# A change to a kernel

A Trainium2 kernel in raw Bass. Each change is traced through the code before it is run; then its result is given, and at the end why.

## The inputs

The reference program's inputs, by name, type and shape:

~~~text
x: float32 [6250, 128]
src: int32 [106250]
dst: int32 [106250]
edge_weight: float32 [106250]
edge_weight1: float32 [106250, 1]
L0_gnn_Wl: float32 [128, 128]
L0_gnn_bl: float32 [128]
L0_gnn_Wr: float32 [128, 128]
L0_gnn_br: float32 [128]
L0_gnn_We: float32 [1, 128]
L0_gnn_att: float32 [128]
L0_gnn_bias_out: float32 [128]
L0_gnn_bn_gamma: float32 [128]
L0_gnn_bn_beta: float32 [128]
L1_gnn_msg_w: float32 [256, 128]
L1_gnn_msg_b: float32 [128]
L1_gnn_msg_g: float32 [128]
L1_gnn_msg_beta: float32 [128]
L1_gnn_upd_w: float32 [256, 128]
L1_gnn_upd_b: float32 [128]
L1_gnn_upd_g: float32 [128]
L1_gnn_upd_beta: float32 [128]
L1_gnn_gate_w: float32 [128, 1]
L1_gnn_gate_b: float32 [1]
~~~

## The kernel

This version passes the check below. Parts that the changes do not touch are left out, as marked.

~~~python
from contextlib import ExitStack
import concourse.bass as bass
from concourse import mybir
F32 = mybir.dt.float32
I32 = mybir.dt.int32
I16 = mybir.dt.int16
BF16 = mybir.dt.bfloat16
ALU = mybir.AluOpType
ACT = mybir.ActivationFunctionType
AX_X = mybir.AxisListType.X
P = 128
N = 6250
D = 128
E = 106250
PP = 125
NT = 50
GT = 4
GROUPS = [(t, min(t + GT, NT)) for t in range(0, NT, GT)]
NG = len(GROUPS)
SLOT_GROUPS = [len(range(u, NG, 3)) for u in range(3)]
QT = 10
NQ = NT // QT
PIECES = [(0, 4), (4, 16), (16, 28), (28, 40), (40, NT)]
# ... lines 24 to 44 left out
def gnn_layers(nc, a, out):
    with ExitStack() as ctx:
# ... lines 47 to 66 left out
        node_x = sb("node_x", [PP, NT, D])
        node_h = sb("node_h", [PP, NT, D])
        feat_all = sb("feat_all", [P, NT * D])
        feat_h = feat_all[:, 0:NT * PP].rearrange("p (t n) -> p t n", n=PP)
        gated_beta = feat_all[0:PP, :].rearrange("p (t f) -> p t f", f=D)
        cnt = sb("cnt", [PP, NT])
# ... lines 73 to 80 left out
        b_lr = sb("b_lr", [P, 2 * D])
# ... lines 82 to 88 left out
        msg_w = sb("msg_w", [P, 2, D])
        msg_wc = sb("msg_wc", [P, 2 * D])
        msg_b = sb("msg_b", [P, 2 * D])
# ... lines 92 to 99 left out
        wmean = sb("wmean", [P, 4])
        umean = sb("umean", [P, 4])
        stats = sb("stats", [PP, NT, 6])
        ln_a = sb("ln_a", [PP, NT])
        ln_b = sb("ln_b", [PP, NT])
        rstd = sb("rstd", [PP, NT])
        nmr = sb("nmr", [PP, NT])
        gate = sb("gate", [PP, NT])
        rest = sb("rest", [PP, NT])
        factor = sb("factor", [PP, NT])
# ... lines 110 to 115 left out
        bn_st = sb("bn_st", [P, NT // 2, 6])
# ... lines 117 to 136 left out
        zrow = sb("zrow", [P, QT, SW])
# ... lines 138 to 185 left out
        st_all = take(NT * SW).rearrange("p (t s) -> p t s", s=SW)
        at[0] = dense
        msum = take(NT * D).rearrange("p (t f) -> p t f", f=D)
# ... lines 189 to 204 left out
        s_wa = sem("s_wa")
        s_wb = sem("s_wb")
# ... lines 207 to 228 left out
        s_centred = sem("s_centred")
# ... lines 230 to 275 left out
        class MessagePairs(Pairs):
            def __init__(self, n):
# ... lines 278 to 283 left out
                self.rstd = sem(f"rstd_{n}")
# ... lines 285 to 316 left out
        def ge(eng, s, v):
            if type(v) is not int or v > 0:
# ... lines 319 to 328 left out
        def node_cols(table, p0, p1, t0, t1):
            return table[0:N, :].rearrange("(p t) f -> p t f", t=NT)[p0:p1, t0:t1, :]
# ... lines 331 to 335 left out
        def value(eng, ap, top):
            settle(eng)
            return nc.values_load(ap, engines=[eng.engine], min_val=0, max_val=top,
                                  skip_runtime_bounds_check_because="the list is built within these bounds")
# ... lines 340 to 362 left out
        def there(k, lag, end):
            if end is not None:
                return end - lag < 0
            return type(k) is not int or k - lag >= 0
        fields = [a["src"], a["dst"], a["edge_weight"], a["edge_weight1"].rearrange("e a -> (e a)")]
        def load_field(eng, f):
            to = raw if f < 2 else raw.bitcast(F32)
            v = fields[f]
            for c0, c1 in CHUNK_ROWS:
                eng.dma_start(to[c0:c1, f, :], v[c0 * CH:c1 * CH].rearrange("(c e) -> c e", e=CH)).then_inc(s_edges[f], 16)
            eng.dma_start(to[FULL_CH:FULL_CH + 1, f, 0:REST_E], row_of(v[FULL_CH * CH:E])).then_inc(s_edges[f], 16)
        first_weights = [
            (w_lr[:, 0:D], a["L0_gnn_Wl"]), (w_lr[:, D:2 * D], a["L0_gnn_Wr"]),
            (b_lr[:, 0:D], row_of(a["L0_gnn_bl"]).to_broadcast([P, D])),
            (b_lr[:, D:2 * D], row_of(a["L0_gnn_br"]).to_broadcast([P, D])),
        ]
# ... lines 379 to 384 stand in the diff
            (msg_b[:, D:2 * D], row_of(a["L1_gnn_msg_b"]).to_broadcast([P, D])),
            (msg_g[:, :], row_of(a["L1_gnn_msg_g"]).to_broadcast([P, D])),
            (msg_beta[:, :], row_of(a["L1_gnn_msg_beta"]).to_broadcast([P, D])),
            (upd_w[:, 0:D], a["L1_gnn_upd_w"][0:D, :]), (upd_m[:, :], a["L1_gnn_upd_w"][D:2 * D, :]),
            (upd_w[:, D:D + 1], a["L1_gnn_gate_w"]),
            (upd_b[:, :], row_of(a["L1_gnn_upd_b"]).to_broadcast([P, D])),
            (gate_b[:, :], row_of(a["L1_gnn_gate_b"]).to_broadcast([P, 1])),
# ... lines 392 to 398 stand in the diff
            for q in range(NQ):
                for p0, p1 in NODE_ROWS:
                    sp.dma_start(node_x[p0:p1, q * QT:(q + 1) * QT, :],
                                 node_cols(a["x"], p0, p1, q * QT, (q + 1) * QT)).then_inc(s_x[q], 16)
            sp.wait_ge(s_padded, 1)
            for f in (0, 2, 3):
                load_field(sp, f)
            def store_rows(n, g):
                t0, t1 = GROUPS[g]
                sp.wait_ge(s_row, n * NGX + g + 1)
                for p0, p1 in NODE_ROWS:
# ... lines 410 to 414 left out
            def pair_of(k):
                settle(sp)
                _, (c, b) = nc.values_load_multi_w_load_instructions(
                    pair_list[bass.ds(k, 1), 0:2], engines=[sp.engine], min_val=0, max_val=N,
                    skip_runtime_bounds_check_because="the list is built within these bounds")
# ... lines 420 to 436 left out
            def feed(n, s):
                back = 2 - n
                def slot(k, u, end):
                    v = u % 2
                    w = (u - back) % 2
                    if n == 0 and type(k) is int and k == 2:
# ... lines 443 to 479 left out
                firsts = []
                for k in range(2):
                    c, b = pair_of(k)
                    firsts.append((c, b))
                    load_dst(s, k, k, c)
                return firsts
            def first_windows(n, s, firsts):
                for u in range(3):
                    sp.wait_ge(s_dst_out[u], 32 * (n + 1) * SLOT_GROUPS[u])
                for k, (c, b) in enumerate(firsts):
# ... lines 490 to 496 stand in the diff
            blocks = block_count(sp)
            last = pair_count(sp)
            sp.wait_ge(s_list, 16)
            sp.wait_ge(s_dpout, 32)
            firsts = []
            for k in range(2):
                c, b = pair_of(k)
                load_dst(gat, k, k, c)
                if k == 0:
                    for u in range(3):
# ... lines 507 to 522 left out
            for q in range(NQ):
                sp.dma_start(state0[:, :].rearrange("(p t) f -> p t f", p=P)[:, q * QT:(q + 1) * QT, :],
# ... lines 525 to 538 left out
            sp.dma_start(factor_rows[0:N, :].rearrange("(p t) a -> p (t a)", t=NT), factor[:, :]).then_inc(s_fac_out, 16)
# ... lines 540 to 562 left out
        def _(pool):
# ... lines 564 to 589 left out
            def gather_pair(n, s, k, u):
                pool.wait_ge(s.rec[u], turns(s, k, u, U, 16, last))
                table = (a["x"], x1_rows)[n] if type(k) is int and k == 0 else src_table[n]
                for b, (t0, t1) in enumerate(BLK):
                    if type(k) is not int or k >= U:
# ... lines 595 to 614 left out
            for to, v in other_weights:
                pool.dma_start(to, v).then_inc(s_wb, 16)
# ... lines 617 to 630 left out
            def first_slot(k, u, end):
                if type(k) is not int or k > 0:
# ... lines 633 to 636 left out
            for q in range(NQ):
                pool.dma_start(state1[:, :].rearrange("(p t) f -> p t f", p=P)[:, q * QT:(q + 1) * QT, :],
                               zrow[:, :, 0:D]).then_inc(s_zero1, 16)
            pool.wait_ge(s_x1_out, NG * 32)
            def second_slot(k, u, end):
                if type(k) is int and k == 1:
# ... lines 643 to 659 left out
                i = nc.tensor.matmul(rows_ps[g % 2][0:PP, t - t0, :], feat_h[:, t, :], weights[:, :], start=True, stop=True)
            i.then_inc(s_proj, 1)
        def spread_chunks(pe):
            pe.wait_ge(s_cstat, 1)
            for q in range(2):
                i = nc.tensor.matmul(banks[7][:, q * P:q * P + NCH], cstat[0:NCH, q:q + 1].to_broadcast([NCH, P]),
                                     ident[0:NCH, 0:NCH], start=True, stop=True)
            i.then_inc(s_crow, 1)
        def tables(pe, n, weights):
            turn_rows(pe, n, 0)
            for g in range(NG):
# ... lines 671 to 677 stand in the diff
        def raw_group(n, b):
            return n * NGX + NG + b
        def raw_turn(pe, n, b):
            t0, t1 = BLK[b]
            pe.wait_ge(s_norm, raw_group(n, b) + 1)
            for t in range(t0, t1):
                j = t - t0
                i = nc.tensor.transpose(raw_bank[b][:, j * P:(j + 1) * P], xg[:, 0, t * P:(t + 1) * P], ident[:, :])
            i.then_inc(s_tr, 1)
        def raw_project(pe, n, b, weights):
            t0, t1 = BLK[b]
# ... lines 689 to 694 left out
        def _(pe):
            pe.wait_ge(s_ident, 1)
            pe.wait_ge(s_wa, NWA * 16)
            tables(pe, 0, w_lr)
# ... lines 699 to 702 left out
            def gat_message(k, u, b):
# ... lines 704 to 714 left out
                if type(k) is int and k == 0:
# ... lines 716 to 791 left out
            pe.wait_ge(s_centred, 1)
            tables(pe, 1, msg_wc)
            msg_bank = banks[0:4]
            def msg_message(k, u, b):
# ... lines 796 to 803 left out
                if type(k) is int and k == 0:
# ... lines 805 to 831 left out
            def msg_slot(k, u, end):
                for b in range(NB):
                    if there(k, 0, end):
                        msg_message(k, u, b)
                    lagged(msg_sums, k, u, b, 3, end)
                    if end == -2 and b < 2:
                        own_in_bank(2 + b)
            def update_own(g):
                t0, t1 = GROUPS[g]
                pe.wait_ge(s_row, NGX + NG)
                ge(pe, s_zh, g - 1)
                for t in range(t0, t1):
                    i = nc.tensor.matmul(rows_ps[g % 2][0:PP, t - t0, 0:D + 1], feat_h[:, t, :], upd_w[:, :], start=True, stop=True)
                i.then_inc(s_u, 1)
            pe.wait_ge(s_wb, NWB * 16)
            pe.wait_ge(s_centred, 2)
            for g in range(NG):
                update_own(g)
                if g in RAW_TURN:
                    raw_turn(pe, 1, RAW_TURN.index(g))
                if g in RAW_PROJECT:
                    raw_project(pe, 1, RAW_PROJECT.index(g), msg_wc)
            pe.wait_ge(s_zh, NG)
            all_pairs(pe, msg_slot, last, 1)
            pe.wait_ge(msg.sq, (last + U) * NB)
            for g in (0, 1):
                own_in_bank(g)
            pe.wait_ge(msg.state, last + U)
            for g in (4, 5):
# ... lines 861 to 869 left out
                t0, t1 = GROUPS[g]
                pe.wait_ge(s_mt, g + 1)
                for t in range(t0, t1):
                    i = nc.tensor.matmul(z_bank(g)[:, t - t0, :], mt[:, g % 2, t - t0, 0:PP], upd_m[:, :],
                                         start=False, stop=(t == t1 - 1), skip_group_check=True)
                i.then_inc(s_u, 1)
            turn_msg(0)
            for g in range(NG):
                if g + 1 < NG:
                    turn_msg(g + 1)
                if g >= NZ:
# ... lines 881 to 887 stand in the diff
            return PART0[n] + len(PARTS[n])
        def part_of(n, g):
            return next(h for h, (t0, t1) in enumerate(PARTS[n]) if GROUPS[g][1] <= t1)
        OUT_PARTS = [(g, min(g + 2, NG)) for g in range(0, NG, 2)]
        def out_part(g):
            return g // 2
        def part_cols(p):
            g0, g1 = OUT_PARTS[p]
            return GROUPS[g0][0], GROUPS[g1 - 1][1]
        SCALED_ACT = [g for g in range(NG) if g % 2 == 1]
        def t_end(g):
            return GROUPS[g][1]
        FIRST = next(g for g in range(NG) if GROUPS[g][1] == HALVES[0][1]) + 1
        @block.scalar
        def _(act):
            for to, v in first_weights:
                act.dma_start(to, v).then_inc(s_wa, 16)
            act.wait_ge(s_padded, 1)
            load_field(act, 1)
            def deviations(n, h):
                t0, t1 = PARTS[n][h]
                act.wait_ge(s_var, PART0[n] + h + 1)
                nc.scalar.activation(ln_b[:, t0:t1], ln_a[:, t0:t1], ACT.Sqrt, bias=eps_col[0:PP, :]).then_inc(s_sqrt, 1)
# ... lines 911 to 914 left out
            def norm_rows(n, g):
                t0, t1 = GROUPS[g]
                act.wait_ge(s_norm_scale, PART0[n] + part_of(n, g) + 1)
                for t in range(t0, t1):
                    i = nc.scalar.activation(node_h[:, t, :], node_x[:, t, :], ACT.Identity, bias=nmr[:, t:t + 1],
                                             scale=rstd[:, t:t + 1])
                i.then_inc(s_norm, 1)
            def weights_part(h):
                if h == 0:
                    act.wait_ge(s_padrow, 3)
                    act.wait_ge(s_edges[3], 48)
                    v = raw[0:NCH + 1, 3, :].bitcast(F32).rearrange("c (p t) -> c t p", t=T)
                else:
                    act.wait_ge(s_ewp, 2)
                    v = ewl[0:NCH + 1, :].rearrange("c (t p) -> c t p", t=T)
                nc.scalar.activation(ewp[0:NCH + 1, h, :].rearrange("c (t p) -> c t p", t=T), v, ACT.Copy).then_inc(s_ewp, 1)
            def destinations():
# ... lines 932 to 937 stand in the diff
                for g in range(ahead):
                    norm_rows(n, g)
                if n == 1:
# ... lines 941 to 948 stand in the diff
                act.wait_ge(s_var, raw_part(n) + 1)
                nc.scalar.activation(raw_b[:, :], raw_a[:, :], ACT.Sqrt, bias=eps_col[:, :]).then_inc(s_sqrt, 1)
            def raw_norm(n, b):
                act.wait_ge(s_norm_scale, raw_part(n) + 1)
                for t in range(*BLK[b]):
                    rows_t = xg[:, 0, t * P:(t + 1) * P]
                    i = nc.scalar.activation(rows_t, rows_t, ACT.Identity, bias=raw_nmr[:, t:t + 1], scale=raw_rstd[:, t:t + 1])
                i.then_inc(s_norm, 1)
            def raw_features(n, b):
                t0, t1 = BLK[b]
                cols = slice(0, (t1 - t0) * P)
# ... lines 960 to 1018 left out
                ge(act, s.state, k)
                nc.scalar.activation(eshift[0:W, :], shift[0:W, :], ACT.Exp).then_inc(s.esh, 1)
            def gat_slot(k, u, end):
                for b in range(NB):
                    if there(k, 0, end):
                        gat_low(k, u, b)
                    if b == 2 and there(k, 2, end):
                        gat_shift(k - 2, (u - 2) % U)
                    lagged(gat_prob, k, u, b, 6, end)
                    if b == 0 and there(k, -1, end):
                        split_high(gat, k + 1, (u + 1) % U)
# ... lines 1030 to 1035 stand in the diff
            def gelu(g):
                t0, t1 = GROUPS[g]
# ... lines 1038 to 1043 stand in the diff
            nc.scalar.activation(bn_s[:, 0:1], bn_mv[:, 1:2], ACT.Sqrt, bias=eps_col[:, :]).then_inc(s_bn_std, 1)
            act.wait_ge(s_scale, 2)
            for g, (t0, t1) in enumerate(GROUPS):
                nc.scalar.activation(feat_y[:, t0:t1, :], feat_y[:, t0:t1, :], ACT.Identity,
                                     bias=bn_s[:, 3:4], scale=bn_s[:, 2:3]).then_inc(s_ys, 1)
            tables_of(1)
            msg_bank = banks[0:4]
            def msg_squares(k, u, b):
                s, c = msg, b % 2
                t0, t1 = BLK[b]
                act.wait_ge(s.hg, nth(k, b) + 1)
# ... lines 1055 to 1069 left out
            def gated_offset(t):
                i = nc.scalar.activation(gated_beta[:, t, :], upd_beta[0:PP, :], ACT.Copy, scale=gate[:, t:t + 1])
                if t == NT - 1:
                    i.then_inc(s_scaled, 1)
            def msg_slot(k, u, end):
                for b in range(NB):
# ... lines 1076 to 1082 left out
                    if end in BETA_PAIRS:
                        n = BETA_PAIRS.index(end) * NB + b
                        for t in range(n * NT // 12, (n + 1) * NT // 12):
# ... lines 1086 to 1092 left out
            for g in range(NG):
                gate_of(g)
                if g in RAW_NORM:
                    raw_norm(1, RAW_NORM.index(g))
                if g in RAW_FEATURES:
                    raw_features(1, RAW_FEATURES.index(g))
# ... lines 1099 to 1106 left out
            def out_squares(g):
# ... lines 1108 to 1110 left out
                for t in range(t0, t1):
                    i = nc.scalar.activation(out_sq[:, t - t0, :], z_bank(g)[:, t - t0, :], ACT.Square, accum_out=ln_a[:, t:t + 1])
                i.then_inc(s_squares, 1)
            def out_root(p):
                t0, t1 = part_cols(p)
                act.wait_ge(s_squares, OUT_PARTS[p][1])
                nc.scalar.activation(ln_b[:, t0:t1], ln_a[:, t0:t1], ACT.Sqrt, bias=eps_col[0:PP, :], scale=1.0 / D).then_inc(s_sqrt, 1)
            def scale_out(g):
# ... lines 1119 to 1121 left out
                for t in range(t0, t1):
                    i = nc.scalar.activation(msum[0:PP, t, :], msum[0:PP, t, :], ACT.Copy, scale=nmr[:, t:t + 1])
# ... lines 1124 to 1131 left out
                    scale_out(g - 2)
                if g + 2 < NG:
                    msg_features(g + 2)
            for g in (NG - 2, NG - 1):
                if g in SCALED_ACT:
                    scale_out(g)
        @block.vector
        def _(dve):
            chain = [0]
            def link(i):
                chain[0] += 1
# ... lines 1143 to 1153 stand in the diff
                link(dve.scalar_tensor_tensor(out=la, in0=lb, scalar=D / 4.0, in1=la, op0=ALU.mult, op1=ALU.add))
# ... lines 1155 to 1160 stand in the diff
            def row_stats(rows_of, t):
                dve.bn_stats(stats[:, t, :], rows_of[:, t, :]).then_inc(s_stats, 1)
            def add_bias(n, g, bias):
                t0, t1 = GROUPS[g]
                nt = t1 - t0
                if n == 0 and g == 0:
                    dve.wait_ge(s_wa, NWA * 16)
                dve.wait_ge(s_proj, n * NGX + g + 1)
                ge(dve, s_src_out[g % 3], 32 * (n * SLOT_GROUPS[g % 3] + g // 3))
                ge(dve, s_dst_out[g % 3], 32 * (n * SLOT_GROUPS[g % 3] + g // 3))
                for h in range(2):
                    f = slice(h * D, (h + 1) * D)
                    i = dve.tensor_tensor(rows[0:PP, g % 3, h, 0:nt, :], rows_ps[g % 2][0:PP, 0:nt, f],
                                          bias[0:PP, f].unsqueeze(1).to_broadcast([PP, nt, D]), ALU.add)
                i.then_inc(s_row, 1)
            def raw_scale(n, s):
# ... lines 1177 to 1180 left out
                dve.wait_ge(s_stats, STAT0[n] + NT + T)
                me, mo, ve, vo = (raw_stats[:, :, i] for i in (1, 4, 2, 5))
                dve.tensor_tensor(raw_a[:, :], ve, vo, ALU.add)
                link(dve.tensor_tensor(raw_b[:, :], me, mo, ALU.subtract))
                link(dve.tensor_tensor(raw_b[:, :], raw_b[:, :], raw_b[:, :], ALU.mult))
                link(dve.scalar_tensor_tensor(out=raw_a[:, :], in0=raw_b[:, :], scalar=D / 4.0, in1=raw_a[:, :], op0=ALU.mult, op1=ALU.add))
                link(dve.tensor_scalar(raw_a[:, :], raw_a[:, :], 1.0 / D, None, ALU.mult))
                dve.tensor_tensor(raw_nmr[:, :], me, mo, ALU.add)
                dve.drain().then_inc(s_var, 1)
                dve.wait_ge(s_sqrt, raw_part(n) + 1)
                link(dve.reciprocal(raw_rstd[:, :], raw_b[:, :]))
                dve.scalar_tensor_tensor(out=raw_nmr[:, :], in0=raw_nmr[:, :], scalar=-0.5, in1=raw_rstd[:, :], op0=ALU.mult,
                                         op1=ALU.mult).then_inc(s_norm_scale, 1)
            def raw_rows(n, b, bias):
# ... lines 1195 to 1197 left out
                dve.tensor_tensor(xg[:, 0, t0 * P:t1 * P].rearrange("p (j f) -> p j f", f=D),
                                  raw_bank[b][:, 0:nt * P].rearrange("p (j f) -> p j f", f=D),
                                  bias[:, 0:D].unsqueeze(1).to_broadcast([P, nt, D]), ALU.add).then_inc(s_row, 1)
            def tables(n, bias, between):
                for g in range(NG):
                    if g in between:
                        between[g]()
                    add_bias(n, g, bias)
# ... lines 1206 to 1208 left out
            dve.drain().then_inc(s_padded, 1)
            dve.memset(eps_col[:, :], EPS)
            dve.memset(msg_b[:, 0:D], 0.0)
            dve.memset(zrow[:, :, :], 0.0).then_inc(s_zrow, 1)
            link(dve.memset(zeros_c, 0.0))
            dve.wait_ge(s_zrow, 1)
            dve.memset(zrow[:, :, C_NMAX:C_NMAX + 1], BIG).then_inc(s_zrow, 1)
            def x_stats(q):
                dve.wait_ge(s_x[q], 32)
                for t in range(q * QT, (q + 1) * QT):
                    row_stats(node_x, t)
            def opening():
                for q in range(2):
# ... lines 1222 to 1230 stand in the diff
                dve.tensor_reduce(cspan[0:FULL_CH, 3:4], dst_f[0:FULL_CH, REST_E:CH], AX_X, ALU.min)
            def chunk_greatest():
                link(dve.tensor_reduce(cspan[0:NCH, 0:1], dst_f[0:NCH, :], AX_X, ALU.max))
                link(dve.tensor_tensor(cstat[0:FULL_CH, 0:1], cstat[0:FULL_CH, 0:1], cspan[0:FULL_CH, 3:4], ALU.min))
            def chunk_windows():
                sp_, q_, r_ = (cspan[0:NCH, i:i + 1] for i in range(3))
                link(dve.tensor_tensor(sp_, sp_, cstat[0:NCH, 0:1], ALU.subtract))
                link(dve.tensor_scalar(sp_, sp_, 0.0, None, ALU.max))
                link(dve.tensor_scalar(q_, sp_, 1.0 / W, None, ALU.mult))
                link(dve.tensor_copy(cint[0:NCH, :], q_))
                link(dve.tensor_copy(q_, cint[0:NCH, :]))
                link(dve.scalar_tensor_tensor(out=r_, in0=q_, scalar=-float(W), in1=sp_, op0=ALU.mult, op1=ALU.add))
                t_ = cspan[0:NCH, 3:4]
                link(dve.tensor_scalar(t_, r_, float(W), None, ALU.is_ge))
                link(dve.tensor_tensor(q_, q_, t_, ALU.add))
                link(dve.tensor_scalar(t_, r_, 0.0, None, ALU.is_lt))
                link(dve.tensor_tensor(q_, q_, t_, ALU.subtract))
                dve.tensor_scalar(cstat[0:NCH, 1:2], q_, 1.0, None, ALU.add).then_inc(s_cstat, 1)
            def count_pairs():
                dve.wait_ge(s_crow, 1)
                link(dve.tensor_copy(crow[:, :, 0:NCH], banks[7][:, 0:2 * P].rearrange("p (q c) -> p q c", q=2)[:, :, 0:NCH]))
                link(dve.tensor_tensor_scan(ends, crow[:, 1, 0:NCH], zeros_c, 0.0, ALU.add, ALU.add))
                link(dve.tensor_tensor(first, ends, crow[:, 1, 0:NCH], ALU.subtract))
                link(dve.scalar_tensor_tensor(out=first, in0=first, scalar=-float(W), in1=crow[:, 0, 0:NCH], op0=ALU.mult,
                                              op1=ALU.add))
                link(dve.tensor_scalar(pf[0:1, 0:1], ends[0:1, NCH - 1:NCH], -1.0, None, ALU.add))
                link(dve.tensor_copy(pi[0:1, 0:1], pf[0:1, 0:1]))
                link(dve.tensor_scalar(pi[0:1, 0:1], pi[0:1, 0:1], 2, 2, ALU.logical_shift_right, ALU.logical_shift_left))
                link(dve.tensor_scalar(counts[:, 0:1], pi[0:1, 0:1], 2 * U, None, ALU.subtract))
                link(dve.tensor_scalar(pf[0:1, 1:2], pi[0:1, 0:1], U + P - 1.0, None, ALU.add))
                link(dve.tensor_copy(pi[0:1, 1:2], pf[0:1, 1:2]))
                link(dve.tensor_scalar(counts[:, 1:2], pi[0:1, 1:2], 7, None, ALU.logical_shift_right))
                dve.drain().then_inc(s_counts, 1)
                dve.wait_ge(s_iota, 4)
            def rest_of_weights(h):
                ew = raw[0:NCH + 1, 3, :].bitcast(F32).rearrange("c (p t) -> c t p", t=T)
                left = ewl[0:NCH + 1, :].rearrange("c (t p) -> c t p", t=T)
                dve.wait_ge(s_padrow, 3)
                dve.wait_ge(s_edges[3], 48)
                dve.wait_ge(s_ewp, 2 * h + 1)
                if h == 0:
                    dve.tensor_tensor(left, ew, ewp[0:NCH + 1, 0, :].rearrange("c (t p) -> c t p", t=T), ALU.subtract).then_inc(s_ewp, 1)
# ... lines 1273 to 1279 stand in the diff
                dve.tensor_tensor(we_part[:, 2, :], we_row[:, :], we_part[:, 1, :], ALU.subtract).then_inc(s_we, 1)
            def list_block(kb):
                ge(dve, s_blk, kb * 2)
                dve.tensor_scalar(hit, ends, k_col[:, :], None, ALU.is_le, ALU.add, accum_out=lcol[:, 0:1]).then_inc(s_blk1, 1)
                dve.wait_ge(s_blk1, kb * 3 + 1)
                dve.scalar_tensor_tensor(out=hit2, in0=iota_c[:, :], scalar=lcol[:, 0:1], in1=first, op0=ALU.is_equal,
                                         op1=ALU.mult, accum_out=lcol[:, 1:2]).then_inc(s_blk1, 1)
                dve.wait_ge(s_blk1, kb * 3 + 2)
                dve.scalar_tensor_tensor(out=lcol[:, 2:3], in0=k_col[:, :], scalar=float(W), in1=lcol[:, 1:2],
                                         op0=ALU.mult, op1=ALU.add).then_inc(s_blk1, 1)
                dve.wait_ge(s_blk1, kb * 3 + 3)
                dve.tensor_scalar(lcol[:, 3:4], lcol[:, 2:3], float(N), None, ALU.min).then_inc(s_blk2, 1)
                dve.tensor_scalar(k_col[:, :], k_col[:, :], float(P), None, ALU.add).then_inc(s_blk, 1)
                dve.wait_ge(s_blk2, kb + 1)
                ge(dve, s_list, kb * 16)
                dve.tensor_copy(lout[:, 0:1], lcol[:, 0:1])
                dve.tensor_copy(lout[:, 1:2], lcol[:, 3:4])
                dve.tensor_copy(lout[:, 3:4], lcol[:, 3:4])
                dve.tensor_copy(lout[:, 2:3].bitcast(F32), lcol[:, 3:4]).then_inc(s_blk, 1)
                dve.wait_ge(s_blk, kb * 2 + 2)
# ... lines 1300 to 1307 stand in the diff
            blocks = block_count(dve)
# ... lines 1309 to 1315 stand in the diff
            link(dve.tensor_reduce(wmean[:, 2:3], msg_b[:, D:2 * D], AX_X, ALU.add))
            link(dve.tensor_scalar(wmean[:, 0:3], wmean[:, 0:3], 1.0 / D, None, ALU.mult))
            for h in range(2):
                link(dve.tensor_scalar(msg_wc[:, h * D:(h + 1) * D], msg_w[:, h, :], wmean[:, h:h + 1], None, ALU.subtract))
            link(dve.tensor_scalar(msg_b[:, D:2 * D], msg_b[:, D:2 * D], wmean[:, 2:3], None, ALU.subtract))
            dve.drain().then_inc(s_centred, 1)
            rest_of_weights(1)
            for b in range(NB):
                raw_rows(0, b, b_lr)
            dve.wait_ge(s_rec, 6 * 16)
            dve.wait_ge(s_dpout, 32)
            dve.wait_ge(s_ews, 32)
            dve.wait_ge(s_list, blocks * 16)
            settle(dve)
            def lagged(stage, k, u, b, lag, end):
                back = -((b - lag) // NB)
                if there(k, back, end):
                    stage(k - back, (u - back) % U, (b - lag) % NB)
            m_bank, logit_bank = banks[0:2], banks[2:4]
            sum_bank = [banks[6], banks[7]]
            def one_hot(s, k, u):
                v = u % 2
                dve.wait_ge(s.dst[v], turns(s, k, v, 2, 32, last))
                dve.tensor_tensor(node_id[:, v:v + 1], iota_p[:, :], pair_info[:, v, 2:3].bitcast(F32), ALU.add).then_inc(s.id, 1)
                dve.wait_ge(s.id, k + 1)
                ge(dve, s.m, nth(k - 2, NB))
                if s is gat:
                    dve.tensor_scalar(oht[0:W, v, :], dstb[0:W, v, :], node_id[0:W, v:v + 1], None, ALU.is_equal, ALU.add,
# ... lines 1344 to 1346 left out
            def mask(k, u, b):
# ... lines 1348 to 1350 left out
                dve.tensor_scalar(nmask[0:W, v, cols], dstb[0:W, v, cols], node_id[0:W, v:v + 1], BIG, ALU.not_equal,
                                  ALU.mult).then_inc(s.mask, 1)
            def split_rest(s, k, u):
# ... lines 1354 to 1356 left out
                dve.tensor_tensor(dres[0:W, :], dwin[0:W, v, :], dws[0:W, v, 0, :], ALU.subtract).then_inc(s.res, 1)
            def split_low(s, k, u):
                v = u % 2
                dve.wait_ge(s.mid, k + 1)
                dve.tensor_tensor(dws[0:W, v, 2, :], dres[0:W, :], dws[0:W, v, 1, :], ALU.subtract).then_inc(s.split, 1)
# ... lines 1362 to 1368 left out
            def gat_max(k, u, b):
# ... lines 1370 to 1375 left out
                dve.tensor_tensor_reduce(neg_l[0:W, v, t0 * P:t1 * P], logit_bank[b % 2][0:W, 0:(t1 - t0) * P],
                                         nmask[0:W, v, t0 * P:t1 * P], 1.0, BIG, ALU.add, ALU.min,
                                         nlocs[0:W, v, b:b + 1]).then_inc(s.negl, 1)
                if b == NB - 1:
                    dve.wait_ge(s.negl, nth(k, NB))
                    ge(dve, s.state, k - 3)
                    dve.tensor_reduce(nloc[0:W, u:u + 1], nlocs[0:W, v, :], AX_X, ALU.min).then_inc(s.nloc, 1)
            def gat_merge(k, u):
# ... lines 1384 to 1390 left out
                dve.tensor_tensor(st_out[0:W, v, C_CNT:C_CNT + 1], st_in[0:W, v, C_CNT:C_CNT + 1], cloc[0:W, u:u + 1], ALU.add)
                dve.wait_ge(s.nnew, k + 1)
                new = st_out[0:W, v, C_NMAX:C_NMAX + 1]
                dve.tensor_tensor(shift[0:W, 0:1], new, st_in[0:W, v, C_NMAX:C_NMAX + 1], ALU.subtract).then_inc(s.sh, 1)
                dve.tensor_tensor(shift[0:W, 1:2], new, nloc[0:W, u:u + 1], ALU.subtract).then_inc(s.sh, 1)
            def gat_add(k, u):
                s, v = gat, u % 2
                dve.wait_ge(s.sum, nth(k, NB))
                dve.tensor_reduce(den[0:W, v:v + 1], dens[0:W, v, :], AX_X, ALU.add).then_inc(s.part, 1)
                dve.wait_ge(s.esh, k + 1)
                dve.tensor_scalar(part[0:W, 0:D], sum_bank[v][0:W, 0:D], eshift[0:W, 1:2], None, ALU.mult).then_inc(s.part, 1)
                dve.wait_ge(s.part, 3 * k + 2)
                dve.tensor_scalar(part[0:W, D:D + 1], den[0:W, v:v + 1], eshift[0:W, 1:2], None, ALU.mult).then_inc(s.part, 1)
                dve.wait_ge(s.part, 3 * k + 3)
                dve.scalar_tensor_tensor(out=st_out[0:W, v, 0:D + 1], in0=st_in[0:W, v, 0:D + 1], scalar=eshift[0:W, 0:1],
                                         in1=part[0:W, :], op0=ALU.mult, op1=ALU.add)
                dve.drain().then_inc(s.state, 1)
# ... lines 1408 to 1431 left out
            def attention(q):
                t0, t1 = PIECES[q]
                dve.wait_ge(s_x[q], 64)
                rows_q = st_all[0:PP, t0:t1, :]
                f = factor[:, t0:t1]
                link(dve.tensor_scalar(f, rows_q[:, :, C_DEN], 1e-16, None, ALU.add))
                link(dve.reciprocal(f, f))
                link(dve.scalar_tensor_tensor(out=f, in0=rows_q[:, :, C_NMAX], scalar=BIG / 10, in1=f, op0=ALU.is_lt, op1=ALU.mult))
                dve.tensor_copy(cnt[:, t0:t1], rows_q[:, :, C_CNT])
                dve.tensor_tensor(rows_q[:, :, 0:D], rows_q[:, :, 0:D], f.unsqueeze(2).to_broadcast([PP, t1 - t0, D]),
                                  ALU.mult).then_inc(s_att, 1)
            def batch_stats(g):
                t0, t1 = GROUPS[g]
                dve.wait_ge(s_gelu, g + 1)
# ... lines 1446 to 1451 stand in the diff
                while done < NG and t_end(done) <= PIECES[q][0]:
                    batch_stats(done)
                    done += 1
            for g in range(done, NG):
                batch_stats(g)
            dve.wait_ge(s_bnst, NG)
            dve.bn_aggr(bn_mv[:, :], bn_st[:, :, :].rearrange("p c s -> p (c s)")).then_inc(s_bn, 1)
            dve.wait_ge(s_bn_std, 1)
            link(dve.reciprocal(bn_s[:, 1:2], bn_s[:, 0:1]))
            dve.tensor_tensor(bn_s[:, 2:3], bn_s[:, 1:2], bn_gamma[:, :], ALU.mult).then_inc(s_scale, 1)
            dve.wait_ge(s_scale, 1)
            link(dve.tensor_tensor(bn_s[:, 1:2], bn_s[:, 2:3], bn_mv[:, 0:1], ALU.mult))
            dve.tensor_tensor(bn_s[:, 3:4], bn_beta[:, :], bn_s[:, 1:2], ALU.subtract).then_inc(s_scale, 1)
            link(dve.tensor_scalar(factor[:, :], cnt[:, :], 1e-8, None, ALU.add))
            link(dve.reciprocal(factor[:, :], factor[:, :]))
            link(dve.scalar_tensor_tensor(out=factor[:, :], in0=cnt[:, :], scalar=0.0, in1=factor[:, :], op0=ALU.is_gt, op1=ALU.mult))
            dve.sem_inc(s_factor, 1)
            def add_x(g):
                t0, t1 = GROUPS[g]
                dve.wait_ge(s_yb, g + 1)
                dve.tensor_tensor(node_x[:, t0:t1, :], turn_ps[g % 2][0:PP, 0:t1 - t0, :], node_x[:, t0:t1, :],
                                  ALU.add).then_inc(s_x1, 1)
            def x1_stats(g):
# ... lines 1475 to 1478 left out
                if t1 == HALVES[0][1]:
                    layer_norm_scale(1, 0)
# ... lines 1481 to 1485 left out
            layer_norm_scale(1, 1)
            def update_means():
                dve.tensor_reduce(umean[:, 0:1], upd_w[:, 0:D], AX_X, ALU.add)
                dve.tensor_reduce(umean[:, 1:2], upd_m[:, :], AX_X, ALU.add)
                link(dve.tensor_reduce(umean[:, 2:3], upd_b[:, :], AX_X, ALU.add))
                link(dve.tensor_scalar(umean[:, 0:3], umean[:, 0:3], 1.0 / D, None, ALU.mult))
            def update_centred():
                for q, weights in enumerate((upd_w[:, 0:D], upd_m[:, :], upd_b[:, :])):
                    i = dve.tensor_scalar(weights, weights, umean[:, q:q + 1], None, ALU.subtract)
                i.then_inc(s_centred, 1)
            tables(1, msg_b, {2: update_means, 4: update_centred})
            raw_scale(1, msg)
            def own_part(g):
# ... lines 1499 to 1501 left out
                dve.tensor_scalar(rest[:, t0:t1], gate[:, t0:t1], -1.0, 1.0, ALU.mult, ALU.add).then_inc(s_rest, 1)
                dve.wait_ge(s_rest, g + 1)
                dve.scalar_tensor_tensor(out=node_h[:, t0:t1, :], in0=node_h[:, t0:t1, :], scalar=0.0,
                                         in1=rest[:, t0:t1].unsqueeze(2).to_broadcast([PP, nt, D]), op0=ALU.max,
                                         op1=ALU.mult).then_inc(s_held, 1)
                dve.wait_ge(s_held, 2 * g + 1)
                dve.tensor_tensor(node_x[:, t0:t1, :], node_x[:, t0:t1, :], node_h[:, t0:t1, :], ALU.add).then_inc(s_held, 1)
                dve.wait_ge(s_held, 2 * g + 2)
                dve.tensor_tensor(node_h[:, t0:t1, :], rows_ps[g % 2][0:PP, 0:nt, 0:D],
                                  upd_b[0:PP, :].unsqueeze(1).to_broadcast([PP, nt, D]), ALU.add).then_inc(s_zh, 1)
            dve.wait_ge(s_centred, 2)
            dve.wait_ge(s_x1_out, NG * 32)
            for g in range(NG):
                own_part(g)
                if g in RAW_ROWS:
                    raw_rows(1, RAW_ROWS.index(g), msg_b)
            msg_bank = banks[0:4]
            def msg_relative(k, u):
# ... lines 1520 to 1522 left out
                dve.tensor_scalar(rel[:, v, :], rec[:, u, T:2 * T], pair_info[:, v, 2:3].bitcast(F32), None,
                                  ALU.subtract).then_inc(s.rel, 1)
            PM = [(0, BLK[1][1]), (BLK[1][1], T)]
            def msg_prob(k, u, h):
# ... lines 1527 to 1529 left out
                for t in range(*PM[h]):
                    i = dve.tensor_scalar(pm[:, v, t, 0:W], iota_w[:, :], rel[:, v, t:t + 1], rec[:, u, 2 * T + t:2 * T + t + 1],
                                          ALU.is_equal, ALU.mult)
                i.then_inc(s.pm, 1)
            def msg_scale(k, u, b):
# ... lines 1535 to 1539 left out
                dve.tensor_tensor(hgs[:, c, 0:nt * P].rearrange("p (j f) -> p j f", f=D),
                                  msg_bank[b][:, 0:nt * P].rearrange("p (j f) -> p j f", f=D),
                                  msg_g[:, :].unsqueeze(1).to_broadcast([P, nt, D]), ALU.mult).then_inc(s.hg, 1)
            def msg_norm(k, u, b):
# ... lines 1544 to 1547 left out
                dve.reciprocal(rstd_e[:, c, 0:nt], std_e[:, c, 0:nt]).then_inc(s.rstd, 1)
                dve.wait_ge(s.rstd, nth(k, b) + 1)
                dve.wait_ge(s.hg, nth(k, b) + 1)
                ge(dve, s.zr, nth(k, b) - 1)
                for j in range(nt):
                    i = dve.scalar_tensor_tensor(out=xz[:, c, j * P:(j + 1) * P], in0=hgs[:, c, j * P:(j + 1) * P],
                                                 scalar=rstd_e[:, c, j:j + 1], in1=msg_beta[:, :], op0=ALU.mult, op1=ALU.add)
                i.then_inc(s.z, 1)
            def msg_add(k, u):
# ... lines 1557 to 1560 left out
                dve.scalar_tensor_tensor(out=st_out[0:W, v, 0:D], in0=sum_bank[v][0:W, 0:D], scalar=fac_in[0:W, v:v + 1],
                                         in1=st_in[0:W, v, 0:D], op0=ALU.mult, op1=ALU.add).then_inc(s.state, 1)
# ... lines 1563 to 1587 left out
            def gain(g):
                t0, t1 = GROUPS[g]
                dve.wait_ge(s_squares, g + 1)
                dve.tensor_tensor(msum[0:PP, t0:t1, :], z_bank(g)[:, 0:t1 - t0, :],
                                  upd_g[0:PP, :].unsqueeze(1).to_broadcast([PP, t1 - t0, D]), ALU.mult).then_inc(s_gain, 1)
            def gated_scale(p):
                t0, t1 = part_cols(p)
                dve.wait_ge(s_sqrt, PART0[2] + p + 1)
                link(dve.reciprocal(rstd[:, t0:t1], ln_b[:, t0:t1]))
                dve.tensor_tensor(nmr[:, t0:t1], rstd[:, t0:t1], gate[:, t0:t1], ALU.mult).then_inc(s_norm_scale, 1)
            def finish(g):
                t0, t1 = GROUPS[g]
                rows_g = msum[0:PP, t0:t1, :]
                if g in SCALED_ACT:
                    dve.wait_ge(s_scaled, SCALED_ACT.index(g) + 2)
                    i = dve.tensor_tensor(rows_g, rows_g, gated_beta[:, t0:t1, :], ALU.add)
                else:
                    dve.wait_ge(s_gain, g + 1)
                    dve.wait_ge(s_norm_scale, PART0[2] + out_part(g) + 1)
                    for t in range(t0, t1):
                        i = dve.scalar_tensor_tensor(out=msum[0:PP, t, :], in0=msum[0:PP, t, :], scalar=nmr[:, t:t + 1],
                                                     in1=gated_beta[:, t, :], op0=ALU.mult, op1=ALU.add)
                i.then_inc(s_offset, 1)
                dve.wait_ge(s_offset, g + 1)
                dve.scalar_tensor_tensor(out=node_x[:, t0:t1, :], in0=rows_g, scalar=0.0, in1=node_x[:, t0:t1, :], op0=ALU.max,
                                         op1=ALU.add).then_inc(s_fin, 1)
# ... lines 1614 to 1644 left out
~~~

## The check

Each version is built for the chip and then run in the instruction-level simulator with its race detector on. The run must end, and the outputs must be finite and agree with the reference within bounds. A version can fail by a data race, a semaphore race, a deadlock, NaN or inf, wrong values, a read of memory that it has not written, or a refusal by the build. The simulator fills memory that was never written with NaN and refuses most reads of bytes that still belong to an earlier tile. The race detector takes semaphore waits and drains, with what follows from them, as order. Queue order serves between TensorE's matmuls and transposes, except in the row-tile case below; on another engine it does not order a compute instruction's write after an earlier compute instruction's read, whatever the distance. It also counts as data races, when nothing orders them, two engines on one PSUM bank and 32-partition quadrant, reads included; two matmuls from different row tiles of one tiling mode into one bank and quadrant; and two Pool instructions in which different Q7 cores both read or both write the same 16 partitions, the cores being counted from each operand's start partition. A wait on an engine's compute instruction covers its earlier compute instructions. Most reads of SBUF or PSUM bytes last written under another tensor's name are refused, padding included.

## Change 1, to the kernel above

~~~diff
--- before.py
+++ after.py
@@ -379,6 +379,8 @@
         other_weights = [
             (we_row[:, :], a["L0_gnn_We"].to_broadcast([P, D])),
             (att_col[:, :], col_of(a["L0_gnn_att"])),
+        ]
+        later_weights = [
             (gat_bias[:, :], col_of(a["L0_gnn_bias_out"])),
             (bn_gamma[:, :], col_of(a["L0_gnn_bn_gamma"])), (bn_beta[:, :], col_of(a["L0_gnn_bn_beta"])),
             (msg_w[:, :, :], a["L1_gnn_msg_w"].rearrange("(h k) f -> k h f", h=2)),
@@ -392,7 +394,7 @@
             (upd_g[:, :], row_of(a["L1_gnn_upd_g"]).to_broadcast([P, D])),
             (upd_beta[:, :], row_of(a["L1_gnn_upd_beta"]).to_broadcast([P, D])),
         ]
-        NWA, NWB = len(first_weights), len(other_weights)
+        NWA, NWE, NWB = len(first_weights), len(other_weights), len(other_weights) + len(later_weights)
         @block.sync
         def _(sp):
             sp.dma_start(rec[:, 0, 0:T].bitcast(I32), a["src"][0:CH].rearrange("(p t) -> p t", t=T)).then_inc(gat.rec[0], 16)
@@ -490,7 +492,7 @@
                     load_window(n, s, k, b)
             for g in range(NG):
                 store_rows(0, g)
-                if g == 8:
+                if g == 10:
                     sp.wait_ge(s_blk3, 1)
                     sp.dma_start(pair_list[0:P, :], lout).then_inc(s_list, 16)
             sp.wait_ge(s_counts, 1)
@@ -671,7 +673,7 @@
                 if g + 1 < NG:
                     turn_rows(pe, n, g + 1)
                 project(pe, n, g, weights)
-                if n == 0 and g == 6:
+                if n == 0 and g == 8:
                     spread_chunks(pe)
         RAW_NORM, RAW_TURN, RAW_FEATURES, RAW_PROJECT, RAW_ROWS = (range(i, i + 2 * NB, 2) for i in (1, 3, 4, 5, 6))
         raw_bank = [banks[i] for i in (0, 1, 6, 7)]
@@ -881,7 +883,7 @@
                     own_in_bank(g)
                 update(g)
         HALVES = [(0, 2 * QT), (2 * QT, NT)]
-        PARTS = [[(0, QT), (QT, 2 * QT), (2 * QT, NT)], HALVES]
+        PARTS = [[(0, QT), (QT, 2 * QT), (2 * QT, 3 * QT), (3 * QT, NT)], HALVES]
         PART0 = [0, len(PARTS[0]) + 1, len(PARTS[0]) + len(PARTS[1]) + 2]
         STAT0 = [0, NT + T]
         def raw_part(n):
@@ -932,6 +934,7 @@
                 act.wait_ge(s_dstf, 1)
                 nc.scalar.activation(dperm[0:NCH + 1, :].rearrange("c (t p) -> c t p", t=T),
                                      dst_f[0:NCH + 1, :].rearrange("c (p t) -> c t p", t=T), ACT.Copy).then_inc(s_dperm, 1)
+            DEVIATIONS = [0, 1, 5]
             def tables_of(n):
                 deviations(n, 0)
                 ahead = FIRST if n == 1 else 2
@@ -941,8 +944,8 @@
                     deviations(n, 1)
                 for g in range(NG):
                     features(n, g)
-                    if n == 0 and g + 2 < NG and part_of(0, g + 2) > part_of(0, g + 1):
-                        deviations(n, part_of(0, g + 2))
+                    if n == 0 and g in DEVIATIONS:
+                        deviations(n, DEVIATIONS.index(g) + 1)
                     if ahead <= g + 2 < NG:
                         norm_rows(n, g + 2)
             def raw_deviations(n):
@@ -1030,6 +1033,9 @@
                     if b == 2 and there(k, -1, end):
                         split_mid(gat, k + 1, (u + 1) % U)
                     lagged(gat_exp, k, u, b, 4, end)
+                if end is not None and end in (-4, -3):
+                    for to, v in later_weights[0:7] if end == -4 else later_weights[7:]:
+                        act.dma_start(to, v).then_inc(s_wb, 16)
             split_high(gat, 0, 0)
             split_mid(gat, 0, 0)
             all_pairs(act, gat_slot, last, 2)
@@ -1038,6 +1044,7 @@
                 act.wait_ge(s_yt, g + 1)
                 nc.scalar.activation(feat_y[:, t0:t1, :], turn_ps[g % 2][:, 0:t1 - t0, 0:PP], ACT.Gelu,
                                      bias=gat_bias[:, :]).then_inc(s_gelu, 1)
+            act.wait_ge(s_wb, NWB * 16)
             for g in range(NG):
                 gelu(g)
             act.wait_ge(s_bn, 1)
@@ -1143,11 +1150,14 @@
                 i.then_inc(s_dve, 1)
                 dve.wait_ge(s_dve, chain[0])
             def layer_norm_scale(n, h):
+                layer_norm_variance(n, h)
+                layer_norm_inverse(n, h)
+            def layer_norm_variance(n, h):
                 t0, t1 = PARTS[n][h]
                 dve.wait_ge(s_stats, STAT0[n] + t1)
                 me, mo = stats[:, t0:t1, 1], stats[:, t0:t1, 4]
                 ve, vo = stats[:, t0:t1, 2], stats[:, t0:t1, 5]
-                la, lb, nm, rs = ln_a[:, t0:t1], ln_b[:, t0:t1], nmr[:, t0:t1], rstd[:, t0:t1]
+                la, lb, nm = ln_a[:, t0:t1], ln_b[:, t0:t1], nmr[:, t0:t1]
                 dve.tensor_tensor(la, ve, vo, ALU.add)
                 link(dve.tensor_tensor(lb, me, mo, ALU.subtract))
                 link(dve.tensor_tensor(lb, lb, lb, ALU.mult))
@@ -1155,6 +1165,9 @@
                 link(dve.tensor_scalar(la, la, 1.0 / D, None, ALU.mult))
                 dve.tensor_tensor(nm, me, mo, ALU.add)
                 dve.drain().then_inc(s_var, 1)
+            def layer_norm_inverse(n, h):
+                t0, t1 = PARTS[n][h]
+                lb, nm, rs = ln_b[:, t0:t1], nmr[:, t0:t1], rstd[:, t0:t1]
                 dve.wait_ge(s_sqrt, PART0[n] + h + 1)
                 link(dve.reciprocal(rs, lb))
                 dve.scalar_tensor_tensor(out=nm, in0=nm, scalar=-0.5, in1=rs, op0=ALU.mult, op1=ALU.mult).then_inc(s_norm_scale, 1)
@@ -1222,9 +1235,10 @@
                     x_stats(q)
                     layer_norm_scale(0, q)
                 x_stats(2)
+                layer_norm_variance(0, 2)
             def later_columns():
                 x_stats(4)
-                layer_norm_scale(0, 2)
+                layer_norm_scale(0, 3)
             def chunk_spans():
                 dve.wait_ge(s_dstf, 1)
                 dve.tensor_reduce(cstat[0:NCH, 0:1], dst_f[0:NCH, 0:REST_E], AX_X, ALU.min)
@@ -1273,7 +1287,7 @@
                 else:
                     dve.tensor_tensor(ewp[0:NCH + 1, 2, :], ewl[0:NCH + 1, :], ewp[0:NCH + 1, 1, :], ALU.subtract).then_inc(s_ewp, 1)
             def edge_row_parts():
-                dve.wait_ge(s_wb, NWB * 16)
+                dve.wait_ge(s_wb, NWE * 16)
                 link(dve.tensor_copy(we_part[:, 0, :], we_row[:, :]))
                 link(dve.tensor_tensor(we_row[:, :], we_row[:, :], we_part[:, 0, :], ALU.subtract))
                 link(dve.tensor_copy(we_part[:, 1, :], we_row[:, :]))
@@ -1300,8 +1314,8 @@
                 settle(dve)
                 dve.drain().then_inc(s_blk3, 1)
             last = 0
-            tables(0, b_lr, {0: opening, 1: lambda: x_stats(3), 2: later_columns, 3: chunk_spans, 4: chunk_greatest,
-                             5: chunk_windows, 7: count_pairs, 8: lambda: list_block(0)})
+            tables(0, b_lr, {0: opening, 1: lambda: layer_norm_inverse(0, 2), 2: lambda: x_stats(3), 4: later_columns, 5: chunk_spans,
+                             6: chunk_greatest, 7: chunk_windows, 9: count_pairs, 10: lambda: list_block(0)})
             raw_scale(0, gat)
             rest_of_weights(0)
             edge_row_parts()
@@ -1309,7 +1323,7 @@
             last = pair_count(dve)
             with dve.Fori(1, blocks, 1) as kb:
                 list_block(kb)
-            dve.wait_ge(s_wb, NWB * 16)
+            dve.wait_ge(s_wb, NWE * 16)
             link(dve.memset(natt[:, :], -1.0))
             dve.tensor_scalar(natt[:, :], natt[:, :], att_col[:, :], None, ALU.mult).then_inc(s_natt, 1)
             dve.tensor_reduce(wmean[:, 0:2], msg_w[:, :, :], AX_X, ALU.add)
@@ -1446,6 +1460,7 @@
                 for c in range(t0 // 2, t1 // 2):
                     i = dve.bn_stats(bn_st[:, c, :], feat_y[:, 2 * c:2 * c + 2, :].rearrange("p t n -> p (t n)"))
                 i.then_inc(s_bnst, 1)
+            dve.wait_ge(s_wb, NWB * 16)
             done = 0
             for q in range(NQ):
                 attention(q)
~~~

### Trace

1. The diff, in order.
- `other_weights` keeps `we_row` and `att_col`. A new list, `later_weights`, takes `gat_bias`, `bn_gamma`, `bn_beta`, `msg_w`, `msg_b`, `msg_g`, `msg_beta`, the `upd_*` weights and `gate_b`.
- `NWE` = 2 is new, and `NWB` stays the total.
- SP stores the first list block at g == 10, formerly 8. PE runs `spread_chunks` (bank 7) at g == 8, formerly 6.
- `PARTS[0]` has four parts, which shifts `PART0`.
- ACT issues `deviations` at g in `[0, 1, 5]`.
- ACT issues `later_weights` in `gat_slot` at `end` -4 and -3, and waits `NWB * 16` before the gelus.
- `layer_norm_scale` is split into variance and inverse.
- The `between` hooks move to 0, 1, 2, 4, 5, 6, 7, 9 and 10.
- `edge_row_parts` and the wait before `natt` drop to `NWE * 16`. A DVE wait for `NWB * 16` is added before `attention`.

2. Parts and semaphores. `PARTS[0]` ends at 10, 20, 30 and 50. `part_of` gives g0 and g1 part 0, g2 to g4 part 1 (ends 12, 16, 20), g5 and g6 part 2 (ends 24, 28), and g7 (end 32) onward part 3. ACT issues `deviations` 1 after `features(0)` and before `norm_rows(0, 2)`, 2 after `features(1)`, and 3 after `features(5)` and before `norm_rows(0, 7)`. Each part's deviation precedes its first use. The s_sqrt order is 0, 1, 2, 3, matching `PART0[n] + h + 1`.

3. Can DVE and ACT block each other over part 1? `opening` waits for s_sqrt 2 before DVE adds any bias. ACT needs `features(0, 0)` first, which needs the turn of group 0. PE does that with `turn_rows(pe, n, 0)` ahead of any project. No bias is needed, so this proceeds.

4. Part 2. `opening` ends with `layer_norm_variance(0, 2)`, which waits for s_stats 30; `x_stats(0)`, `(1)` and `(2)` supply exactly 30. The inverse runs before `add_bias(1)` and waits for s_sqrt 3. That needs `features(1)`, and PE turns group 1 at g = 0 ahead of `project(0)`. The middle trip, `norm_rows(0, 5)` at ACT g = 3, waits for s_norm_scale 3, which the inverse gives.

5. Part 3. `later_columns` runs before `add_bias(4)`, after `x_stats(3)` at hook 2, so s_stats reaches 50. It waits for s_sqrt 4, which ACT gives after `features(5)`. The turn of group 5 stands at PE g = 4, before `project(4)`. Ahead of it is `project(3)` into `rows_ps[1]`, which needs `add_bias(1)`, already done. No cycle shows in the printed lines; the waits inside `turn_rows` and `features` are left out.

6. Chunks. `chunk_windows` gives s_cstat at hook 7. `spread_chunks` runs after `project(8)`, which needs the bank that `add_bias(6)` empties. `count_pairs` at hook 9 waits for s_crow, and `add_bias(7)` and `(8)` are issued before it. `list_block(0)` at hook 10 precedes `add_bias(10)`. SP waits for s_blk3 after `store_rows(0, 10)`, and DVE does not wait for s_list in block 0, since `kb * 16` is 0. This holds together at the last trip too: g = 12 needs slot 0 stored from g = 9, and SP stores that before its g == 10 stop.

7. Who writes each moved weight before its first read? `edge_row_parts` reads `we_row`, which is in `other_weights`. Pool's loop `for to, v in other_weights: ... then_inc(s_wb, 16)` gives 2 × 16 = 32 = `NWE * 16`. Covered. `natt` reads `att_col`, also in that list. Both reads see their full counts.

8. The next DVE line after `natt` is `dve.tensor_reduce(wmean[:, 0:2], msg_w[:, :, :], AX_X, ALU.add)`. Is `msg_w` there? It now stands in `later_weights`. The only issue of that list is in ACT's `gat_slot`, for `end` -4 and -3. The omitted lines are unchanged and cannot use the new name, and Pool's loop takes only `other_weights`. The only wait in front of the reduce is `dve.wait_ge(s_wb, NWE * 16)`, which is 32.

9. Could ACT have issued those loads by then? `all_pairs(act, gat_slot, last, 2)` walks the pairs and reaches `end` -4 only near the end. Those pairs need DVE's `one_hot`, `mask` and `gat_max`, and such calls follow the centring in DVE's stream: `raw_rows`, the waits on s_rec and s_list, then the pair functions. `gat_shift` and its like on ACT wait for DVE's increments of the earlier pairs. So every schedule runs the reduce long before `msg_w` is written. This is not a race that may fall well.

10. The same block goes on: `tensor_reduce(wmean[:, 2:3], msg_b[:, D:2 * D], ...)` reads the second half of `msg_b`, also in `later_weights`; only `msg_b[:, 0:D]` has a memset. `msg_wc` is then built from `msg_w` and the bad means, and s_centred is raised. PE's `tables(pe, 1, msg_wc)` would multiply by it. The ACT load later overwrites `msg_b[:, D:2 * D]` with the uncentred bias, and nothing rebuilds `msg_wc`. Even with finite contents the second layer would be wrong.

11. Is the read unordered with the later DMA, so that a race is met first? The DVE reads end in `dve.drain().then_inc(s_centred, 1)`. Later DVE increments, which cover earlier DVE instructions, are awaited by ACT in the pair work before `end` -4. The loads are ordered after the reads, so no race precedes the fault.

12. Remaining late uses. `gelu` reads `gat_bias` after ACT's wait for `NWB * 16`. DVE's batch norm reads `bn_gamma` and `bn_beta` after its new wait. `update_means` comes later still, and PE waits for `NWB * 16` before `update_own`. These close at the full count. The ACT DMAs are HWDGE plain copies without a cast, a form the Trainium skill's DMA page assigns to SP and ACT.

13. Weighing. The reordered hooks, four parts and late consumers hold. The centring block does not: DVE reads `msg_w`, and half of `msg_b`, before any write, on every schedule. Such bytes hold NaN in the simulator, so a NaN report is the alternative naming, but the cause met first is the read of never-written memory. The forecast is a failure at the `wmean` reduce.

Verdict before the run: it reads memory that it has not written, or goes out of bounds (chance of passing: 2 in 100).

### Result

The version read memory that it had not written, or went out of bounds.

~~~text
RuntimeError: Attempt to read data for sbuf tensor msg_w (id: 27) accessed memory that's uninitialized
~~~

## Trying a fix

Steps 8 to 10 already found this: `msg_w` in the message is the operand of the `wmean` reduce, guarded only by `NWE * 16` = 32. A repair can load it and `msg_b[:, D:2 * D]` ahead of that wait. Putting both in `other_weights` leaves DVE's order alone.

~~~diff
--- before.py
+++ after.py
@@ -380,10 +380,10 @@
             (we_row[:, :], a["L0_gnn_We"].to_broadcast([P, D])),
             (att_col[:, :], col_of(a["L0_gnn_att"])),
+            (msg_w[:, :, :], a["L1_gnn_msg_w"].rearrange("(h k) f -> k h f", h=2)),
+            (msg_b[:, D:2 * D], row_of(a["L1_gnn_msg_b"]).to_broadcast([P, D])),
         ]
         later_weights = [
             (gat_bias[:, :], col_of(a["L0_gnn_bias_out"])),
             (bn_gamma[:, :], col_of(a["L0_gnn_bn_gamma"])), (bn_beta[:, :], col_of(a["L0_gnn_bn_beta"])),
-            (msg_w[:, :, :], a["L1_gnn_msg_w"].rearrange("(h k) f -> k h f", h=2)),
-            (msg_b[:, D:2 * D], row_of(a["L1_gnn_msg_b"]).to_broadcast([P, D])),
             (msg_g[:, :], row_of(a["L1_gnn_msg_g"]).to_broadcast([P, D])),
             (msg_beta[:, :], row_of(a["L1_gnn_msg_beta"]).to_broadcast([P, D])),
@@ -1035,5 +1035,5 @@
                     lagged(gat_exp, k, u, b, 4, end)
                 if end is not None and end in (-4, -3):
-                    for to, v in later_weights[0:7] if end == -4 else later_weights[7:]:
+                    for to, v in later_weights[0:5] if end == -4 else later_weights[5:]:
                         act.dma_start(to, v).then_inc(s_wb, 16)
             split_high(gat, 0, 0)
~~~

`NWE` becomes 4, so both early DVE waits ask for 64, which Pool's loop supplies with the two centring inputs included. ACT adds 12 loads, 5 and 7, and `NWB` stays 16. ACT's increments come after DVE's early waits through the pair work, so the shared count stays exact. The remaining risk is a fault the early stop hid: a left-out wait for `NWB`, or an `end` value that never occurs. That weighs less than the closed fault. Chance of passing: 76 in 100.

The patched version stopped with an error in the simulator.

~~~text
RuntimeError: Attempt to update semaphore #116 s_wb but it's being used by a software dma
~~~

### A second try, on top of the first

The `msg_w` read no longer stops the run; a second fault that it hid now shows. The message says that semaphore #116, `s_wb`, is in use by a software DMA when another update reaches it. Pool's loop over `other_weights` raises `s_wb` from SWDGE copies. The change makes ACT raise it too, by HWDGE copies of `later_weights` at `end` -4 and -3. No other printed DMA raises `s_wb`, so ACT's line set it off. The repair can keep ACT's loads and give them a semaphore without software DMAs. `s_wa`, which ACT already raises for `first_weights`, serves and needs no new allocation. Its total becomes 4 + 12 = 16 copies, or 256. The three late waits, on ACT, DVE and PE, must move to it together.

~~~diff
--- before.py
+++ after.py
@@ -395,5 +395,5 @@
             (upd_beta[:, :], row_of(a["L1_gnn_upd_beta"]).to_broadcast([P, D])),
         ]
-        NWA, NWE, NWB = len(first_weights), len(other_weights), len(other_weights) + len(later_weights)
+        NWA, NWE, NWB = len(first_weights), len(other_weights), len(first_weights) + len(later_weights)
         @block.sync
         def _(sp):
@@ -846,5 +846,5 @@
                     i = nc.tensor.matmul(rows_ps[g % 2][0:PP, t - t0, 0:D + 1], feat_h[:, t, :], upd_w[:, :], start=True, stop=True)
                 i.then_inc(s_u, 1)
-            pe.wait_ge(s_wb, NWB * 16)
+            pe.wait_ge(s_wa, NWB * 16)
             pe.wait_ge(s_centred, 2)
             for g in range(NG):
@@ -1036,5 +1036,5 @@
                 if end is not None and end in (-4, -3):
                     for to, v in later_weights[0:5] if end == -4 else later_weights[5:]:
-                        act.dma_start(to, v).then_inc(s_wb, 16)
+                        act.dma_start(to, v).then_inc(s_wa, 16)
             split_high(gat, 0, 0)
             split_mid(gat, 0, 0)
@@ -1045,5 +1045,5 @@
                 nc.scalar.activation(feat_y[:, t0:t1, :], turn_ps[g % 2][:, 0:t1 - t0, 0:PP], ACT.Gelu,
                                      bias=gat_bias[:, :]).then_inc(s_gelu, 1)
-            act.wait_ge(s_wb, NWB * 16)
+            act.wait_ge(s_wa, NWB * 16)
             for g in range(NG):
                 gelu(g)
@@ -1461,5 +1461,5 @@
                     i = dve.bn_stats(bn_st[:, c, :], feat_y[:, 2 * c:2 * c + 2, :].rearrange("p t n -> p (t n)"))
                 i.then_inc(s_bnst, 1)
-            dve.wait_ge(s_wb, NWB * 16)
+            dve.wait_ge(s_wa, NWB * 16)
             done = 0
             for q in range(NQ):
~~~

`s_wb` now has Pool's copies alone, awaited at 64, and `s_wa` has ACT's copies alone. The early PE and DVE waits for `NWA * 16` see their full count, because ACT's late increments follow those waits through the pair work. The late waits ask for 256, exactly what arrives. The risks left are a left-out wait that still pairs `s_wb` with `NWB`, which would hang, and another hidden fault in the reordered hooks. Chance of passing: 80 in 100.

The patched version passed the check.

The pass confirms both halves together: the early loads of `msg_w` and `msg_b`, and ACT's count on `s_wa`. No run tested the second half alone, the patched version was not run on a chip, and the 5 and 7 split is not shown to be needed. The patch cures both faults. It gives up deferring 2 of the 14 loads; a semaphore of ACT's own should also serve, but that was not run.

## Why change 1 failed

A read needs an earlier write that is ordered before it; the check and the first message give this rule. In the first kernel Pool issued all of `other_weights`, and DVE awaited them in full before the centring.

A chip would be harmed by the early read (not run): the code would build `msg_wc` from leftover SBUF bytes, and the later load does not rebuild it.

The second rule comes from the second message: a semaphore in use by Pool's software DMAs may not be updated by ACT's DMAs as well, even where the counts and their order add up. Before the change Pool alone raised it in the printed lines. That stop is the simulator's; no run shows what a chip would do with the shared semaphore.

The trace in hindsight. The forecast was right about the first fault, and step 8 decided it. Step 9 showed that no schedule saves the read, though the calls that drive the pairs, and parts of the pair stages, are in left-out lines. Step 10 found the same fault in `msg_b[:, D:2 * D]`; the patched version loads that early too.

Step 13 was wrong that the "late consumers hold", and step 12 to take the late uses as closed: their counts add up, but the second run stopped on the semaphore that Pool and ACT shared. Step 12 weighed ACT's DMAs as HWDGE copies but did not set them against Pool's software DMAs on that count.

Step 5 left the waits inside `turn_rows` and `features` open, and step 3 rests on them too. The patched version keeps that reordering of parts and hooks, so its pass settles the doubt for the simulator.

To carry over. When a list of loads is split and part of it is issued later by another engine, look up every reader of each moved tensor. Check that the wait in front of the reader counts that tensor's load, and that the reader does not stand upstream of its issue. Check also that Pool's software DMAs and another engine's DMAs do not raise one semaphore.
